# A change to a kernel

A Trainium2 kernel in raw Bass. Each change is traced through the code before it is run; then its result is given, and at the end why.

## The inputs

From the reference program:

~~~python
kernel_name = 'mk_vit_tower_cls_d2_tok_img1024_r4_f31f1c'
~~~

The reference program's inputs, by name, type and shape:

~~~text
x: float32 [16, 3, 96, 96]
cls_tok: float32 [1, 1, 256]
L0_tok_ln1_g: float32 [768]
L0_tok_ln1_b: float32 [768]
L0_tok_W_proj: float32 [768, 256]
L0_tok_b_proj: float32 [256]
L0_tok_ln2_g: float32 [256]
L0_tok_ln2_b: float32 [256]
L0_tok_cls_token: float32 [1, 1, 256]
L0_tok_pos_emb: float32 [1, 37, 256]
L0_attn_ln_gamma: float32 [256]
L0_attn_ln_beta: float32 [256]
L0_attn_W_qkv: float32 [256, 768]
L0_attn_b_qkv: float32 [768]
L0_attn_W_proj: float32 [256, 256]
L0_attn_b_proj: float32 [256]
L0_ffn_gate_w: float32 [8, 256]
L0_ffn_lb_bias: float32 [8]
L0_ffn_w1: float32 [8, 256, 256]
L0_ffn_w2: float32 [8, 256, 256]
L0_ffn_cfc: float32 [256, 256]
L0_ffn_cproj: float32 [256, 256]
L1_attn_Wq: float32 [256, 256]
L1_attn_bq: float32 [256]
L1_attn_Wk: float32 [256, 256]
L1_attn_bk: float32 [256]
L1_attn_Wv: float32 [256, 256]
L1_attn_bv: float32 [256]
L1_attn_Wo: float32 [256, 256]
L1_attn_bo: float32 [256]
L1_ffn_wg: float32 [256, 8]
L1_ffn_W1: float32 [8, 256, 1024]
L1_ffn_b1: float32 [8, 1024]
L1_ffn_W2: float32 [8, 1024, 256]
L1_ffn_b2: float32 [8, 256]
~~~

## The kernel

This version passes the check below. Parts that the changes do not touch are left out, as marked.

~~~python
import concourse.bass as bass
from concourse import mybir
from contextlib import ExitStack
from math import ceil
ALU = mybir.AluOpType
ACT = mybir.ActivationFunctionType
AX_X = mybir.AxisListType.X
F32 = mybir.dt.float32
F32R = mybir.dt.float32r
BF16 = mybir.dt.bfloat16
U32 = mybir.dt.uint32
P = 128
B = 16
T = 38
N = B * T
NT = 5
NP = NT * P
HALF = N // 2
D = 256
KC = D // P
PD = 768
PC = PD // P
H = 16
DH = D // H
HM = P // DH
NPAIR = B // 2
SLOT = 64
E = 8
CAP = int(N / E * 1.25) + 1
FF = 1024
FC = FF // P
SCALE = float(DH) ** -0.5
EPS = 1e-5
TOK_GROUPS = ((0, 2), (2, 4), (4, 5))
RING = 3
COLS = {}
_at = 0
for _name, _n in (("ln1_g", PC), ("ln1_b", PC), ("lng", KC), ("lnb", KC),
# ... lines 39 to 42 left out
NCOLS = _at
ROWS = {}
# ... lines 45 to 48 left out
NROWS = _at
def vit_kernel(nc, patches, scale_tok, shift_a, shift_b, w_patch, w_qkv, w_out, gate, w_moe, w_attn1, wg, w1, w2,
               cols, rows, b2_rows, iota_slots, ident, band, spread, upper, out):
    with ExitStack() as ctx:
        def sb(name, shape, dt=F32):
            return ctx.enter_context(nc.sbuf_tensor(name, shape, dt))
        def sem(name):
            return ctx.enter_context(nc.semaphore(name))
        def part(whole, at, shape, dt=F32):
            n = 1
            for x in shape:
                n *= x
            words = n // 2 if dt == BF16 else n
            ap = whole[:, at:at + words]
            if dt == BF16:
                ap = ap.bitcast(BF16)
            names = "abcd"[:len(shape)]
            spec = f"p ({' '.join(names)}) -> p {' '.join(names)}"
            return ap.rearrange(spec, **dict(zip(names, shape))), at + words
        ps = ctx.enter_context(nc.psum_tensor("ps", [P, 8, 512], F32))
        col = sb("col", [P, NCOLS])
        row = sb("row", [P, NROWS])
        idn = sb("idn", [P, P])
        bandm = sb("bandm", [T, HM * T], BF16)
        spreadm = sb("spreadm", [T, P], BF16)
        upperm = sb("upperm", [P, 2, P], BF16)
        onesm = sb("onesm", [P, P])
        neghalf = sb("neghalf", [P, NT])
        wo0 = sb("wo0", [P, KC, D])
        gatew = sb("gatew", [P, KC, E])
        wgw = sb("wgw", [P, KC, E])
        wat1 = sb("wat1", [P, KC, 4 * D])
        weights = sb("weights", [P, RING * (KC * FF + FC * D)])
        wmoe, _ = part(weights, 0, [E + 1, 2 * KC, D])
        fw1, at = part(weights, 0, [RING, KC, FF])
        fw2, at = part(weights, at, [RING, FC, D])
        early = sb("early", [P, PC * D + KC * 3 * D])
        wz, at = part(early, 0, [PC, D])
        wqkv0, _ = part(early, at, [KC, 3 * D])
        b2r, at = part(early, 0, [E, D])
        iota, _ = part(early, at, [E * CAP])
        values = sb("values", [P, B * HM * 2 * DH])
        vbd, _ = part(values, 0, [B, HM, 2 * DH])
# ... lines 92 to 94 left out
        zt = sb("zt", [P, NT, D])
        h = sb("h", [P, NT, D])
        hb = sb("hb", [P, NT, D])
        xn = sb("xn", [P, NT, D])
        xT = sb("xT", [P, KC, NP])
# ... lines 100 to 102 left out
        st = sb("st", [P, NT, 2, 6])
        mv = sb("mv", [P, NT, 2])
        ve = sb("ve", [P, NT])
        rstd = sb("rstd", [P, NT])
        sd = sb("sd", [P, 2, H, T])
        pe_ = sb("pe_", [P, 4, H, SLOT])
# ... lines 109 to 111 left out
        pT = sb("pT", [P, 2, HM, 2, T])
# ... lines 113 to 128 left out
        with ExitStack() as stage:
            tok, ztr, gsc, sha, shb = (stage.enter_context(nc.sbuf_tensor(n, [P, *x], F32)) for n, x in (
                ("tok", (NT, PD)), ("ztr", (PC, NP)), ("gsc", (NT, D)), ("sha", (NT, D)), ("shb", (NT, D))))
        with ExitStack() as stage:
            kbd = stage.enter_context(nc.sbuf_tensor("kbd", [P, KC, HM, N], F32))
        with ExitStack() as stage:
            xh, xl, w1h, w1l, w2h, w2l, hh, hl = (
                stage.enter_context(nc.sbuf_tensor(n, [P, *x], F32R)) for n, x in (
                    ("xh", (KC, NP)), ("xl", (KC, NP)), ("w1h", (2, KC, D)), ("w1l", (2, KC, D)),
                    ("w2h", (2, KC, D)), ("w2l", (2, KC, D)), ("hh", (2, KC, N)), ("hl", (2, KC, N))))
        with ExitStack() as stage:
            selT = stage.enter_context(nc.sbuf_tensor("selT", [CAP, E, NP], F32R))
            with ExitStack() as inner:
                th, tl, sel = (inner.enter_context(nc.sbuf_tensor(n, [P, *x], F32R)) for n, x in (
                    ("th", (NT, D)), ("tl", (NT, D)), ("sel", (NT, E * CAP))))
            with ExitStack() as inner:
                yh, yl = (inner.enter_context(nc.sbuf_tensor(n, [CAP, E, D], F32R)) for n in ("yh", "yl"))
        def c_(name, i=0, n=1):
            return col[:, COLS[name][0] + i:COLS[name][0] + i + n]
        def r_(name):
            return row[:, ROWS[name][0]:ROWS[name][1]]
        ld_tok = [sem(f"ld_tok{t}") for t in range(NT)]
        ld = {n: sem("ld_" + n) for n in ("col", "row", "b2", "iota", "idn", "masks", "wz", "tokc", "wqkv0", "wo0",
                                          "gate", "wat1")}
        ld_moe = [sem(f"ld_moe{e}") for e in range(E + 1)]
        ld_f = [sem(f"ld_f{r}") for r in range(RING)]
        consts = sem("consts")
        dve = sem("dve")
        var_ready = sem("var_ready")
        rstd_ready = sem("rstd_ready")
        pn_ready = sem("pn_ready")
        ztr_ps = sem("ztr_ps")
        ztr_ready = sem("ztr_ready")
        z_ps = sem("z_ps")
# ... lines 163 to 165 left out
        xn_ready = sem("xn_ready")
        xT_ps = sem("xT_ps")
        xT_ready = sem("xT_ready")
        xl_ready = sem("xl_ready")
        qk_ps = sem("qk_ps")
        kT_ready = sem("kT_ready")
        qT_ready = sem("qT_ready")
# ... lines 173 to 181 left out
        pT_ps = sem("pT_ps")
        pT_ready = sem("pT_ready")
        o_ps = sem("o_ps")
        oT_ready = sem("oT_ready")
        proj_ps = sem("proj_ps")
        lg_ps = sem("lg_ps")
# ... lines 188 to 199 left out
        th_ready = sem("th_ready")
        tl_ready = sem("tl_ready")
# ... lines 202 to 210 left out
        fh_ps = sem("fh_ps")
# ... lines 212 to 217 left out
        res_ready = sem("res_ready")
        stored = sem("stored")
        Y_BANKS = ((0, 1), (2, 3), (4,))
        half_slots = E * CAP // 2
        def expert(n):
            return (n - 1) % (E + 1)
        block = ctx.enter_context(nc.Block())
        @block.sync
        def _(sp):
            def load(dst, src, s):
                sp.dma_start(dst, src).then_inc(s, 16)
            for t in range(2):
                load(tok[:, t, :], patches[:, t, :], ld_tok[t])
            load(idn[:], ident, ld["idn"])
            load(col[:], cols, ld["col"])
            for t in range(2, NT):
                load(tok[:, t, :], patches[:, t, :], ld_tok[t])
            load(wz[:], w_patch, ld["wz"])
            load(row[:], rows, ld["row"])
            load(sha[:], shift_a, ld["tokc"])
            load(shb[:], shift_b, ld["tokc"])
            load(gsc[:], scale_tok, ld["tokc"])
            load(wqkv0[:], w_qkv, ld["wqkv0"])
            load(bandm[:], band, ld["masks"])
            load(spreadm[:], spread, ld["masks"])
            load(upperm[:], upper, ld["masks"])
            load(wo0[:], w_out, ld["wo0"])
            load(gatew[:], gate, ld["gate"])
            load(wgw[:], wg, ld["gate"])
            for n in range(E + 1):
                load(wmoe[:, expert(n)], w_moe[:, expert(n)], ld_moe[expert(n)])
            load(wat1[:], w_attn1, ld["wat1"])
            sp.wait_ge(w1l_ready, E + 1)
            sp.wait_ge(w2l_ready, E + 1)
            load(iota[:], iota_slots, ld["iota"])
            load(b2r[:], b2_rows, ld["b2"])
            for e in range(E):
                if e >= RING:
                    sp.wait_ge(fy_ps, e - RING + 1)
                load(fw1[:, e % RING], w1[:, e], ld_f[e % RING])
                load(fw2[:, e % RING], w2[:, e], ld_f[e % RING])
            for t in range(NT):
                n = min(P, N - t * P)
                sp.wait_ge(res_ready, t + 1)
                sp.dma_start(out[t * P:t * P + n, :], res[0:n, t, :]).then_inc(stored, 16)
            sp.wait_ge(stored, 16 * NT)
        @block.gpsimd
        def _(gp):
            gp.memset(neghalf[:], -0.5).then_inc(consts, 1)
            gp.wait_ge(consts, 1)
            n_rstd = [0]
            def rstd_step(t):
                n_rstd[0] += 1
                gp.wait_ge(var_ready, n_rstd[0])
                gp.tensor_tensor(rstd[:, t:t + 1], ve[:, t:t + 1], neghalf[:, t:t + 1], ALU.pow)\
                  .then_inc(rstd_ready, 1)
            for t in range(NT):
                rstd_step(t)
            gp.memset(qT[:, :, N:NP], 0.0).then_inc(consts, 1)
            gp.memset(oT[:, :, N:NP], 0.0).then_inc(consts, 1)
            gp.wait_ge(ld["tokc"], 48)
            for t in range(NT):
                gp.tensor_tensor(shb[:, t, :], sha[:, t, :], shb[:, t, :], ALU.add).then_inc(shift_ready, 1)
            for step in range(NT + 2):
                for lag in (2, 1, 0):
                    if 0 <= step - lag < NT:
                        rstd_step(step - lag)
            gp.memset(vbd[:], 0.0).then_inc(consts, 1)
            gp.memset(pe_[:], 0.0).then_inc(consts, 1)
            gp.memset(onesm[:], 1.0).then_inc(consts, 1)
            def add_bias(name, n):
                gp.wait_ge(h_ready, NT * n)
                for t in range(NT):
                    gp.tensor_tensor(hb[:, t, :], h[:, t, :], r_(name), ALU.add).then_inc(hb_ready, 1)
            def attention(layer):
                for m in range(KC):
                    gp.wait_ge(kT_ready, 4 * layer + 3 + m)
                    for hh_ in range(HM // 2, HM):
                        ins = gp.tensor_scalar(kbd[:, m, hh_, :], kT[:, m, :], c_("head", hh_), 1.0,
                                               ALU.mult, ALU.mult)
                    ins.then_inc(kbd_pool, 1)
                for p in range(NPAIR):
                    gp.wait_ge(rs_ready, layer * NPAIR + p + 1)
                    w = pe_[:, p % 4, :, 0:T]
                    gp.tensor_tensor(w, w, ri[:, p % 2, :].unsqueeze(2).broadcast_to([P, H, T]), ALU.mult)\
                      .then_inc(pn, 1)
            def low_part(n, k, dst, high_, high_ready, ready):
                gp.wait_ge(high_ready, n + 1)
                gp.tensor_tensor(dst[:, n % 2], wmoe[:, expert(n), k * KC:(k + 1) * KC, :],
                                 high_[:, n % 2].bitcast(F32), ALU.subtract).then_inc(ready, 1)
# ... lines 308 to 322 left out
            attention(1)
            for t in range(NT):
                rstd_step(t)
        @block.scalar
        def _(sc):
            sc.wait_ge(ld["col"], 16)
            for g, (a, b) in enumerate(TOK_GROUPS):
                for i in range(PC // 2):
                    j = g * (PC // 2) + i
# ... lines 332 to 337 left out
            def bank_of_group(g):
                a, b = TOK_GROUPS[g]
                return ps[:, g, 0:KC * (b - a) * P].rearrange("p (c n) -> p c n", c=KC)
            n_xT = [0]
            def xT_evict(kind):
                for g, (a, b) in enumerate(TOK_GROUPS):
                    n_xT[0] += 1
                    sc.wait_ge(xT_ps, n_xT[0])
                    src = bank_of_group(g)
                    if kind == "affine":
                        for c in range(KC):
                            ins = sc.activation(xT[:, c, a * P:b * P], src[:, c, :], ACT.Identity,
                                                scale=c_("lng", c), bias=c_("lnb", c))
                    else:
                        ins = sc.activation((xT if kind == "whole" else xh)[:, :, a * P:b * P], src, ACT.Copy)
                    ins.then_inc(xT_ready, 1)
            def attention(layer):
                xT_evict("whole" if layer else "affine")
                for i, (dst, name, ready) in enumerate(((kT, "bk", kT_ready), (qT, "bq", qT_ready))):
                    for half in range(2):
                        for m in range(KC):
                            n = 4 * i + 2 * half + m
                            sc.wait_ge(qk_ps, 8 * layer + n + 1)
                            sc.activation(dst[:, m, half * HALF:(half + 1) * HALF], ps[:, n, 0:HALF],
                                          ACT.Identity, bias=c_(f"{name}{layer}", m)).then_inc(ready, 1)
                for i in range(NPAIR + 4):
                    n = layer * NPAIR + i
                    if i < NPAIR:
                        sc.wait_ge(s_shifted, n + 1)
                        if i >= 4:
                            sc.wait_ge(pT_ps, n - 4 + 1)
                        elif layer == 0:
                            sc.wait_ge(consts, 6)
                        sc.activation(pe_[:, i % 4, :, 0:T], sd[:, i % 2], ACT.Exp, scale=SCALE)\
                          .then_inc(exp_ready, 1)
                    if i == 1:
                        for g in range(4):
                            sc.wait_ge(v_ps, 4 * layer + g + 1)
                            for par in range(2):
                                q = slice(par * SLOT, (par + 1) * SLOT)
                                src = ps[q, g, :].rearrange("p (b h d) -> p b h d", b=4, h=HM)
                                sc.copy(vbd[q, 4 * g:4 * g + 4, :, par * DH:(par + 1) * DH], src)\
                                  .then_inc(vbd_ready, 1)
                    if 3 <= i < NPAIR + 3:
                        sc.wait_ge(pT_ps, n - 3 + 1)
                        if i - 3 >= 2:
                            sc.wait_ge(o_ps, n - 3 - 1)
                        src = ps[:, 0:2, :].rearrange("p k (h b s) -> p (k h) b s", h=4, b=2)
                        sc.copy(pT[:, (i - 3) % 2], src[:, :, :, 0:T]).then_inc(pT_ready, 1)
                    if i >= 4:
                        p = i - 4
                        sc.wait_ge(o_ps, n - 4 + 1)
                        for m in range(KC):
                            ins = sc.activation(oT[:, m, p * 2 * T:(p + 1) * 2 * T],
                                                ps[:, 2 + p % 2, m * 2 * T:(m + 1) * 2 * T], ACT.Identity,
                                                bias=c_(f"bv{layer}", m))
                        ins.then_inc(oT_ready, 1)
            def high_part(n, k, dst, used, ready):
                if n == 0 or k == 0 and n == 1:
                    pass
                else:
                    sc.wait_ge(*used)
                sc.wait_ge(ld_moe[expert(n)], 16)
                sc.activation(dst[:, n % 2], wmoe[:, expert(n), k * KC:(k + 1) * KC, :], ACT.Copy).then_inc(ready, 1)
            attention(0)
            high_part(0, 0, w1h, None, w1h_ready)
            high_part(1, 0, w1h, None, w1h_ready)
            high_part(0, 1, w2h, None, w2h_ready)
            xT_evict("high")
            for n in range(E + 1):
                for m in range(KC):
                    sc.wait_ge(hid_ps, 2 * n + m + 1)
# ... lines 410 to 425 left out
            xT_evict("whole")
            sc.wait_ge(xn_ready, 4 * NT)
            sc.activation(th[:], xn[:], ACT.Copy).then_inc(th_ready, 1)
            sc.wait_ge(lg_ready, 2)
            sc.activation(sg[:], ga[:], ACT.Exp).then_inc(ex_ready, 1)
            for j in range(4):
                sc.wait_ge(xg_ps, j + 1)
                s = j // 2
                sc.copy(xg[:, j % 2, s * half_slots:(s + 1) * half_slots], ps[:, j, 0:half_slots])\
# ... lines 435 to 438 left out
            def high_y(e):
                sc.wait_ge(yt_ready, e + 1)
                sc.activation(yh[:, e, :], yt[0:CAP, e % 2, :], ACT.Copy).then_inc(yh_ready, 1)
# ... lines 442 to 454 left out
        def _(v):
            own = [0]
            def mark(ins):
                own[0] += 1
                ins.then_inc(dve, 1)
            def settle():
                v.wait_ge(dve, own[0])
            def done(ins):
                mark(ins)
                settle()
            n_rstd = [0]
            def next_rstd():
                n_rstd[0] += 1
                v.wait_ge(rstd_ready, n_rstd[0])
            def stats(src, t):
                settle()
                done(v.bn_stats(st[:, t, 0, :], src[:, t, :]))
                done(v.bn_aggr(mv[:, t, :], st[:, t, 0, :]))
                v.tensor_scalar(ve[:, t:t + 1], mv[:, t, 1:2], EPS, None, ALU.add).then_inc(var_ready, 1)
            def centre(dst, src, t):
                next_rstd()
                return v.tensor_scalar(dst[:, t, :], src[:, t, :], mv[:, t, 0:1], rstd[:, t:t + 1],
                                       ALU.subtract, ALU.mult)
            def patch_stats(t):
                v.wait_ge(ld_tok[t], 16)
                for k in range(2):
                    mark(v.bn_stats(st[:, t, k, :], tok[:, t, k * (PD // 2):(k + 1) * (PD // 2)]))
                settle()
                done(v.bn_aggr(mv[:, t, :], st[:, t].rearrange("p k s -> p (k s)")))
                v.tensor_scalar(ve[:, t:t + 1], mv[:, t, 1:2], EPS, None, ALU.add).then_inc(var_ready, 1)
            patch_stats(0)
            for t in range(NT):
                if t + 1 < NT:
                    patch_stats(t + 1)
                centre(tok, tok, t).then_inc(pn_ready, 1)
            v.wait_ge(ld["row"], 16)
            v.wait_ge(pn_ready, NT)
            for step in range(NT + 3):
                t = step - 3
                if 0 <= t < NT:
                    centre(xn, xn, t).then_inc(xn_ready, 1)
                t = step - 2
                if 0 <= t < NT:
                    mark(centre(xn, h, t))
                    stats(xn, t)
                t = step - 1
                if 0 <= t < NT:
                    if t == 0:
                        v.wait_ge(ld["tokc"], 48)
                    done(v.scalar_tensor_tensor(out=zt[:, t, :], in0=zt[:, t, :], scalar=mv[:, t, 0:1],
                                                in1=gsc[:, t, :], op0=ALU.subtract, op1=ALU.mult))
                    next_rstd()
                    v.wait_ge(shift_ready, t + 1)
                    v.scalar_tensor_tensor(out=h[:, t, :], in0=zt[:, t, :], scalar=rstd[:, t:t + 1],
                                           in1=shb[:, t, :], op0=ALU.mult, op1=ALU.add).then_inc(h_ready, 1)
                    v.wait_ge(h_ready, t + 1)
                    stats(h, t)
                t = step
                if t < NT:
                    v.wait_ge(z_ps, t + 1)
                    mark(v.tensor_tensor(zt[:, t, :], ps[:, (4, 5, 6, 7, 3)[t], 0:D], r_("bz"), ALU.add))
                    stats(zt, t)
            def attention(layer):
                for m in range(KC):
                    v.wait_ge(kT_ready, 4 * layer + 3 + m)
                    for hh_ in range(HM // 2):
                        ins = v.tensor_scalar(kbd[:, m, hh_, :], kT[:, m, :], c_("head", hh_), None, ALU.mult)
                    ins.then_inc(kbd_dve, 1)
                for i in range(NPAIR + 1):
                    if i < NPAIR:
                        n = layer * NPAIR + i
                        v.wait_ge(s_ps, n + 1)
                        s = ps[:, 4 + 2 * (i % 2):6 + 2 * (i % 2), 0:HM * T].rearrange("p m (h k) -> p m h k", h=HM)
                        done(v.tensor_reduce(mx[:, i % 2, :].rearrange("p (m h) -> p m h", m=KC), s, AX_X, ALU.max))
                        if i >= 2:
                            v.wait_ge(exp_ready, n - 1)
                        mb = mx[:, i % 2, :].rearrange("p (m h) -> p m h", m=KC).unsqueeze(3)
                        v.tensor_tensor(sd[:, i % 2].rearrange("p (m h) k -> p m h k", m=KC), s,
                                        mb.broadcast_to([P, KC, HM, T]), ALU.subtract).then_inc(s_shifted, 1)
                    if i >= 1:
                        p = i - 1
                        v.wait_ge(exp_ready, layer * NPAIR + p + 1)
                        done(v.tensor_reduce(rs[:, p % 2, :], pe_[:, p % 4, :, 0:T], AX_X, ALU.add))
                        if p >= 2:
                            v.wait_ge(pn, layer * NPAIR + p - 1)
                        v.reciprocal(ri[:, p % 2, :], rs[:, p % 2, :]).then_inc(rs_ready, 1)
                for step in range(NT + 1):
                    t = step
                    if t < NT:
                        v.wait_ge(proj_ps, layer * NT + t + 1)
                        v.wait_ge(hb_ready, layer * NT + t + 1)
                        mark(v.tensor_tensor(h[:, t, :], ps[:, (4, 5, 6, 7, 3)[t], 0:D], hb[:, t, :], ALU.add))
                        stats(h, t)
                    if step:
                        centre(xn, h, step - 1).then_inc(xn_ready, 1)
            attention(0)
            for g, (a, b) in enumerate(TOK_GROUPS):
                v.wait_ge(xT_ready, len(TOK_GROUPS) + g + 1)
                src = ps[:, g, 0:KC * (b - a) * P].rearrange("p (c n) -> p c n", c=KC)
                v.tensor_tensor(xl[:, :, a * P:b * P], src, xh[:, :, a * P:b * P].bitcast(F32), ALU.subtract)\
                 .then_inc(xl_ready, 1)
            bc = [P, NT, E]
            it = r_("iota").unsqueeze(1).broadcast_to(bc)
            def choices(x):
                for t in range(NT):
                    mark(v.max(m8[:, t, :], x[:, t, :]))
                settle()
                for t in range(NT):
                    mark(v.max_index(i8[:, t, :], m8[:, t, :], x[:, t, :]))
# ... lines 564 to 580 left out
            def squares(n):
                for m in range(KC):
                    v.wait_ge(relu_ready, 2 * n + m + 1)
                    done(v.tensor_tensor(hsq[:, m], rl[:, m], rl[:, m], ALU.mult))
                    v.wait_ge(hh_ready, 2 * n + m + 1)
                    if n >= 2 and m == 0:
                        v.wait_ge(y_ps, 3 * (n - 1))
                    v.tensor_tensor(hl[:, n % 2, m, :].rearrange("p (a b) -> p a b", a=2), hsq[:, m],
                                    hh[:, n % 2, m, :].rearrange("p (a b) -> p a b", a=2).bitcast(F32),
                                    ALU.subtract).then_inc(hl_ready, 1)
            def add_expert(n):
                for k, tiles in enumerate(Y_BANKS):
# ... lines 593 to 595 left out
                    for t in tiles:
# ... lines 597 to 603 left out
                        if n == E:
                            ins.then_inc(h_ready, 1)
                            v.wait_ge(h_ready, NT + t + 1)
                            stats(h, t)
                            if t:
                                centre(xn, h, t - 1).then_inc(xn_ready, 1)
                        elif t == tiles[-1]:
                            ins.then_inc(y_used, 1)
# ... lines 612 to 626 left out
            v.tensor_tensor(ohb[:], it, i8f[:, :, 0:1].broadcast_to(bc), ALU.is_equal).then_inc(oh_ready, 1)
            v.tensor_tensor(ga[:], lg[:], m8[:, :, 0:1].broadcast_to(bc), ALU.subtract).then_inc(lg_ready, 1)
            done(v.tensor_scalar(s5[:, 3, :], i8f[:, :, 0], float(CAP), -1.0, ALU.mult, ALU.add))
            v.wait_ge(th_ready, 1)
            v.tensor_tensor(tl[:], xn[:], th[:].bitcast(F32), ALU.subtract).then_inc(tl_ready, 1)
            v.wait_ge(cum_ps, 1)
            v.wait_ge(oh_ready, 1)
            done(v.tensor_tensor(gb[:], ps[:, 5, 0:NT * E].rearrange("p (t e) -> p t e", e=E), ohb[:], ALU.mult))
# ... lines 635 to 664 left out
        def _(pe):
            def product(out_ap, terms):
                for i, (w, x) in enumerate(terms):
                    ins = pe.matmul(out_ap, w, x, start=(i == 0), stop=(i == len(terms) - 1), skip_group_check=True)
                return ins
            def split_terms(w_parts, x_parts):
                (wh, wl), (xh_, xl_) = w_parts, x_parts
                return [(wh, xh_), (wh, xl_), (wl, xh_)]
            pe.wait_ge(ld["idn"], 16)
            for g, (a, b) in enumerate(TOK_GROUPS):
                pe.wait_ge(pn_ready, b)
                w = (b - a) * P
                for i in range(PC // 2):
                    j = g * (PC // 2) + i
                    if j >= 3:
                        pe.wait_ge(ztr_ready, j - 2)
                    for c in (2 * i, 2 * i + 1):
                        for t in range(a, b):
                            ins = pe.transpose(ps[:, j % 3, (c % 2) * w + (t - a) * P:(c % 2) * w + (t - a + 1) * P],
                                               tok[:, t, c * P:(c + 1) * P], idn[:])
                    ins.then_inc(ztr_ps, 1)
                if g == 0:
                    pe.wait_ge(ld["wz"], 16)
                pe.wait_ge(ztr_ready, 3 * (g + 1))
                for t in range(a, b):
                    product(ps[:, (4, 5, 6, 7, 3)[t], 0:D],
                            [(ztr[:, c, t * P:(t + 1) * P], wz[:, c, :]) for c in range(PC)]).then_inc(z_ps, 1)
            n_xn = [0]
            def xT_make():
                for g, (a, b) in enumerate(TOK_GROUPS):
                    pe.wait_ge(xn_ready, n_xn[0] * NT + b)
                    w = (b - a) * P
                    for c in range(KC):
                        for t in range(a, b):
                            ins = pe.transpose(ps[:, g, c * w + (t - a) * P:c * w + (t - a + 1) * P],
                                               xn[:, t, c * P:(c + 1) * P], idn[:])
                    ins.then_inc(xT_ps, 1)
                n_xn[0] += 1
            def xT_whole():
                pe.wait_ge(xT_ready, len(TOK_GROUPS) * n_xn[0])
            def attention(layer, w, wo, w_in, wo_in):
                xT_make()
# ... lines 707 to 771 left out
                for t in range(NT):
                    pairs = min(NPAIR, ceil((t + 1) * P / (2 * T)))
                    if t == NT - 1:
                        pairs = NPAIR
                    pe.wait_ge(oT_ready, layer * NPAIR + pairs)
                    product(ps[:, (4, 5, 6, 7, 3)[t], 0:D],
                            [(oT[:, k, t * P:(t + 1) * P], wo[:, k, :]) for k in range(KC)]).then_inc(proj_ps, 1)
            attention(0, wqkv0, wo0, ld["wqkv0"], ld["wo0"])
            xT_make()
            pe.wait_ge(ld["gate"], 32)
            def hidden(n):
                pe.wait_ge(w1h_ready, n + 1)
                pe.wait_ge(w1l_ready, n + 1)
                for m in range(KC):
                    if n:
                        pe.wait_ge(relu_ready, 2 * n - 1 + m)
                    else:
                        pe.wait_ge(xl_ready, len(TOK_GROUPS))
                    for half in range(2):
                        cs = slice(half * HALF, (half + 1) * HALF)
                        ins = product(ps[:, 2 * m + half, 0:HALF],
                                      [x for k in range(KC) for x in split_terms(
                                          (w1h[:, n % 2, k, m * P:(m + 1) * P], w1l[:, n % 2, k, m * P:(m + 1) * P]),
                                          (xh[:, k, cs], xl[:, k, cs]))])
                    ins.then_inc(hid_ps, 1)
            def outputs(n):
                pe.wait_ge(w2h_ready, n + 1)
                pe.wait_ge(w2l_ready, n + 1)
                pe.wait_ge(hl_ready, 2 * n + 2)
                for k, tiles in enumerate(Y_BANKS):
                    if n:
                        pe.wait_ge(y_used, 3 * (n - 1) + k + 1)
                    for t in tiles:
                        m = min(P, N - t * P)
                        ts = slice(t * P, t * P + m)
                        ins = product(ps[0:m, 5 + k, (t % 2) * D:(t % 2 + 1) * D],
                                      [x for c in range(KC) for x in split_terms(
                                          (hh[:, n % 2, c, ts], hl[:, n % 2, c, ts]),
                                          (w2h[:, n % 2, c, :], w2l[:, n % 2, c, :]))])
                    ins.then_inc(y_ps, 1)
            hidden(0)
            for t in range(NT):
                ins = product(ps[:, 4, t * E:(t + 1) * E],
                              [(x[:, k, t * P:(t + 1) * P].bitcast(F32), gatew[:, k, :])
                               for k in range(KC) for x in (xh, xl)])
            ins.then_inc(lg_ps, 1)
            for n in range(E + 1):
                if n < E:
                    hidden(n + 1)
                outputs(n)
            attention(1, wat1, wat1[:, :, 3 * D:4 * D], ld["wat1"], ld["wat1"])
            xT_make()
            xT_whole()
            for t in range(NT):
                ins = product(ps[:, 4, t * E:(t + 1) * E],
                              [(xT[:, k, t * P:(t + 1) * P], wgw[:, k, :]) for k in range(KC)])
            ins.then_inc(lg_ps, 1)
            pe.wait_ge(oh_ready, 1)
            for t in range(NT):
                ins = product(ps[:, 5, t * E:(t + 1) * E],
# ... lines 832 to 849 left out
                if t >= 3:
                    ins.then_inc(slotb_ps, 1)
            def up(e):
                pe.wait_ge(ld_f[e % RING], 32 * (e // RING + 1))
                pe.wait_ge(xg_ready, 2 if e == 0 else 4)
                if e >= 2:
                    pe.wait_ge(gelu_ready, 2 * (e - 1))
                for q in range(2):
                    for f in range(4 * q, 4 * q + 4):
                        ins = product(ps[:, 2 * (e % 2) + q, (f % 4) * CAP:(f % 4 + 1) * CAP],
                                      [(fw1[:, e % RING, k, f * P:(f + 1) * P], xg[:, k, e * CAP:(e + 1) * CAP])
                                       for k in range(KC)])
                    ins.then_inc(fh_ps, 1)
            def down(e):
                pe.wait_ge(gelu_ready, 2 * e + 2)
                if e >= 2:
                    pe.wait_ge(yt_ready, e - 1)
                product(ps[0:CAP, 4 + e % 2, 0:D],
                        [(hT[:, e % 2, f, :], fw2[:, e % RING, f, :]) for f in range(FC)]).then_inc(fy_ps, 1)
# ... lines 869 to 879 left out
def layouts(x, cls_tok, L0_tok_ln1_g, L0_tok_ln1_b, L0_tok_W_proj, L0_tok_b_proj, L0_tok_ln2_g, L0_tok_ln2_b,
# ... lines 881 to 887 left out
    def by_token(a):
        a = np.concatenate([a.reshape(N, -1), np.zeros((NP - N, a.shape[-1]), f32)])
        return np.ascontiguousarray(a.reshape(NT, P, -1).transpose(1, 0, 2))
    def by_row(w):
        return np.ascontiguousarray(w.reshape(-1, P, w.shape[-1]).transpose(1, 0, 2))
    def by_col(a):
        return a.reshape(-1, P).T
    def odd_even(w):
        return w.reshape(w.shape[0], H // 2, 2, DH).transpose(0, 2, 1, 3).reshape(w.shape[0], D)
# ... lines 897 to 899 left out
    scale_tok = wide.copy()
    scale_tok[:, 2:] = L0_tok_ln2_g
    shift_a = wide.copy()
    shift_a[:, 0] = cls_tok[0, 0]
    shift_a[:, 1:] = L0_tok_pos_emb[0]
    shift_b = wide.copy()
# ... lines 906 to 911 left out
    w1 = np.ascontiguousarray(L1_ffn_W1.reshape(E, KC, P, FF).transpose(2, 0, 1, 3))
    w2 = np.ascontiguousarray(L1_ffn_W2.reshape(E, FC, P, D).transpose(2, 0, 1, 3))
# ... lines 914 to 922 left out
    band = np.tile(np.where(near, 0.0, -1e30).astype(f32), (1, HM))
# ... lines 924 to 938 left out
def kernel(**inputs):
# ... lines 940 to 945 left out
    args = [nc.dram_tensor(name, a.shape, mb.dt.from_np(a.dtype), kind="ExternalInput").ap()
            for name, a in arrays.items()]
    result = nc.dram_tensor("out_0", (N, D), mb.dt.float32, kind="ExternalOutput").ap()
# ... lines 949 to 952 left out
~~~

## The check

Each version is built for the chip and then run in the instruction-level simulator with its race detector on. The run must end, and the outputs must be finite and agree with the reference within bounds. A version can fail by a data race, a semaphore race, a deadlock, NaN or inf, wrong values, a read of memory that it has not written, or a refusal by the build. The simulator fills memory that was never written with NaN and refuses most reads of bytes that still belong to an earlier tile.

## Change 1, to the kernel above

~~~diff
--- before.py
+++ after.py
@@ -32,6 +32,7 @@
 SCALE = float(DH) ** -0.5
 EPS = 1e-5
 TOK_GROUPS = ((0, 2), (2, 4), (4, 5))
+WARM = (30, 0, 0, 0)
 RING = 3
 COLS = {}
 _at = 0
@@ -74,6 +75,7 @@
         upperm = sb("upperm", [P, 2, P], BF16)
         onesm = sb("onesm", [P, P])
         neghalf = sb("neghalf", [P, NT])
+        first_use = sb("first_use", [P, 2])
         wo0 = sb("wo0", [P, KC, D])
         gatew = sb("gatew", [P, KC, E])
         wgw = sb("wgw", [P, KC, E])
@@ -148,10 +150,11 @@
         def r_(name):
             return row[:, ROWS[name][0]:ROWS[name][1]]
         ld_tok = [sem(f"ld_tok{t}") for t in range(NT)]
-        ld = {n: sem("ld_" + n) for n in ("col", "row", "b2", "iota", "idn", "masks", "wz", "tokc", "wqkv0", "wo0",
+        ld = {n: sem("ld_" + n) for n in ("col", "row", "b2", "iota", "idn", "masks", "wz", "gsc", "shift", "wqkv0", "wo0",
                                           "gate", "wat1")}
         ld_moe = [sem(f"ld_moe{e}") for e in range(E + 1)]
-        ld_f = [sem(f"ld_f{r}") for r in range(RING)]
+        ld_f1 = [sem(f"ld_f1_{r}") for r in range(RING)]
+        ld_f2 = [sem(f"ld_f2_{r}") for r in range(RING)]
         consts = sem("consts")
         dve = sem("dve")
         var_ready = sem("var_ready")
@@ -166,6 +169,7 @@
         xn_ready = sem("xn_ready")
         xT_ps = sem("xT_ps")
         xT_ready = sem("xT_ready")
+        xh_ready = sem("xh_ready")
         xl_ready = sem("xl_ready")
         qk_ps = sem("qk_ps")
         kT_ready = sem("kT_ready")
@@ -218,6 +222,7 @@
         res_ready = sem("res_ready")
         stored = sem("stored")
         Y_BANKS = ((0, 1), (2, 3), (4,))
+        Z_BANKS = (4, 5, 6, 7, 3)
         half_slots = E * CAP // 2
         def expert(n):
             return (n - 1) % (E + 1)
@@ -234,9 +239,9 @@
                 load(tok[:, t, :], patches[:, t, :], ld_tok[t])
             load(wz[:], w_patch, ld["wz"])
             load(row[:], rows, ld["row"])
-            load(sha[:], shift_a, ld["tokc"])
-            load(shb[:], shift_b, ld["tokc"])
-            load(gsc[:], scale_tok, ld["tokc"])
+            load(gsc[:], scale_tok, ld["gsc"])
+            load(sha[:], shift_a, ld["shift"])
+            load(shb[:], shift_b, ld["shift"])
             load(wqkv0[:], w_qkv, ld["wqkv0"])
             load(bandm[:], band, ld["masks"])
             load(spreadm[:], spread, ld["masks"])
@@ -253,9 +258,11 @@
             load(b2r[:], b2_rows, ld["b2"])
             for e in range(E):
                 if e >= RING:
+                    sp.wait_ge(fh_ps, 2 * (e - RING + 1))
+                load(fw1[:, e % RING], w1[:, e], ld_f1[e % RING])
+                if e >= RING:
                     sp.wait_ge(fy_ps, e - RING + 1)
-                load(fw1[:, e % RING], w1[:, e], ld_f[e % RING])
-                load(fw2[:, e % RING], w2[:, e], ld_f[e % RING])
+                load(fw2[:, e % RING], w2[:, e], ld_f2[e % RING])
             for t in range(NT):
                 n = min(P, N - t * P)
                 sp.wait_ge(res_ready, t + 1)
@@ -264,6 +271,8 @@
         @block.gpsimd
         def _(gp):
             gp.memset(neghalf[:], -0.5).then_inc(consts, 1)
+            gp.memset(onesm[:], 1.0).then_inc(consts, 1)
+            gp.memset(vbd[:], 0.0).then_inc(consts, 1)
             gp.wait_ge(consts, 1)
             n_rstd = [0]
             def rstd_step(t):
@@ -275,16 +284,14 @@
                 rstd_step(t)
             gp.memset(qT[:, :, N:NP], 0.0).then_inc(consts, 1)
             gp.memset(oT[:, :, N:NP], 0.0).then_inc(consts, 1)
-            gp.wait_ge(ld["tokc"], 48)
+            gp.memset(pe_[:], 0.0).then_inc(consts, 1)
+            gp.wait_ge(ld["shift"], 32)
             for t in range(NT):
                 gp.tensor_tensor(shb[:, t, :], sha[:, t, :], shb[:, t, :], ALU.add).then_inc(shift_ready, 1)
-            for step in range(NT + 2):
-                for lag in (2, 1, 0):
+            for step in range(NT + 1):
+                for lag in (1, 0):
                     if 0 <= step - lag < NT:
                         rstd_step(step - lag)
-            gp.memset(vbd[:], 0.0).then_inc(consts, 1)
-            gp.memset(pe_[:], 0.0).then_inc(consts, 1)
-            gp.memset(onesm[:], 1.0).then_inc(consts, 1)
             def add_bias(name, n):
                 gp.wait_ge(h_ready, NT * n)
                 for t in range(NT):
@@ -323,8 +330,12 @@
             attention(1)
             for t in range(NT):
                 rstd_step(t)
+            gp.wait_ge(th_ready, 1)
+            gp.tensor_tensor(tl[:], xn[:], th[:].bitcast(F32), ALU.subtract).then_inc(tl_ready, 1)
         @block.scalar
         def _(sc):
+            sc.wait_ge(consts, 1)
+            sc.activation(first_use[:, 0:1], neghalf[:, 0:1], ACT.Exp)
             sc.wait_ge(ld["col"], 16)
             for g, (a, b) in enumerate(TOK_GROUPS):
                 for i in range(PC // 2):
@@ -349,7 +360,9 @@
                             ins = sc.activation(xT[:, c, a * P:b * P], src[:, c, :], ACT.Identity,
                                                 scale=c_("lng", c), bias=c_("lnb", c))
                     else:
-                        ins = sc.activation((xT if kind == "whole" else xh)[:, :, a * P:b * P], src, ACT.Copy)
+                        if kind == "split":
+                            sc.activation(xh[:, :, a * P:b * P], src, ACT.Copy).then_inc(xh_ready, 1)
+                        ins = sc.activation(xT[:, :, a * P:b * P], src, ACT.Copy)
                     ins.then_inc(xT_ready, 1)
             def attention(layer):
                 xT_evict("whole" if layer else "affine")
@@ -362,6 +375,12 @@
                                           ACT.Identity, bias=c_(f"{name}{layer}", m)).then_inc(ready, 1)
                 for i in range(NPAIR + 4):
                     n = layer * NPAIR + i
+                    if 3 <= i < NPAIR + 3:
+                        sc.wait_ge(pT_ps, n - 3 + 1)
+                        if i - 3 >= 2:
+                            sc.wait_ge(o_ps, n - 3 - 1)
+                        src = ps[:, 0:2, :].rearrange("p k (h b s) -> p (k h) b s", h=4, b=2)
+                        sc.copy(pT[:, (i - 3) % 2], src[:, :, :, 0:T]).then_inc(pT_ready, 1)
                     if i < NPAIR:
                         sc.wait_ge(s_shifted, n + 1)
                         if i >= 4:
@@ -378,12 +397,6 @@
                                 src = ps[q, g, :].rearrange("p (b h d) -> p b h d", b=4, h=HM)
                                 sc.copy(vbd[q, 4 * g:4 * g + 4, :, par * DH:(par + 1) * DH], src)\
                                   .then_inc(vbd_ready, 1)
-                    if 3 <= i < NPAIR + 3:
-                        sc.wait_ge(pT_ps, n - 3 + 1)
-                        if i - 3 >= 2:
-                            sc.wait_ge(o_ps, n - 3 - 1)
-                        src = ps[:, 0:2, :].rearrange("p k (h b s) -> p (k h) b s", h=4, b=2)
-                        sc.copy(pT[:, (i - 3) % 2], src[:, :, :, 0:T]).then_inc(pT_ready, 1)
                     if i >= 4:
                         p = i - 4
                         sc.wait_ge(o_ps, n - 4 + 1)
@@ -403,7 +416,7 @@
             high_part(0, 0, w1h, None, w1h_ready)
             high_part(1, 0, w1h, None, w1h_ready)
             high_part(0, 1, w2h, None, w2h_ready)
-            xT_evict("high")
+            xT_evict("split")
             for n in range(E + 1):
                 for m in range(KC):
                     sc.wait_ge(hid_ps, 2 * n + m + 1)
@@ -428,6 +441,7 @@
             sc.activation(th[:], xn[:], ACT.Copy).then_inc(th_ready, 1)
             sc.wait_ge(lg_ready, 2)
             sc.activation(sg[:], ga[:], ACT.Exp).then_inc(ex_ready, 1)
+            sc.activation(first_use[:, 1:2], neghalf[:, 0:1], ACT.Gelu)
             for j in range(4):
                 sc.wait_ge(xg_ps, j + 1)
                 s = j // 2
@@ -466,11 +480,12 @@
             def next_rstd():
                 n_rstd[0] += 1
                 v.wait_ge(rstd_ready, n_rstd[0])
-            def stats(src, t):
+            def stats(src, t, twice=False):
                 settle()
-                done(v.bn_stats(st[:, t, 0, :], src[:, t, :]))
+                done(v.bn_stats(st[:, t, 0, :], src))
                 done(v.bn_aggr(mv[:, t, :], st[:, t, 0, :]))
-                v.tensor_scalar(ve[:, t:t + 1], mv[:, t, 1:2], EPS, None, ALU.add).then_inc(var_ready, 1)
+                a, b = (1.0 + EPS, EPS * EPS) if twice else (1.0, EPS)
+                v.tensor_scalar(ve[:, t:t + 1], mv[:, t, 1:2], a, b, ALU.mult, ALU.add).then_inc(var_ready, 1)
             def centre(dst, src, t):
                 next_rstd()
                 return v.tensor_scalar(dst[:, t, :], src[:, t, :], mv[:, t, 0:1], rstd[:, t:t + 1],
@@ -487,33 +502,25 @@
                 if t + 1 < NT:
                     patch_stats(t + 1)
                 centre(tok, tok, t).then_inc(pn_ready, 1)
-            v.wait_ge(ld["row"], 16)
-            v.wait_ge(pn_ready, NT)
-            for step in range(NT + 3):
-                t = step - 3
-                if 0 <= t < NT:
-                    centre(xn, xn, t).then_inc(xn_ready, 1)
+            v.wait_ge(ld["gsc"], 16)
+            for step in range(NT + 2):
                 t = step - 2
                 if 0 <= t < NT:
-                    mark(centre(xn, h, t))
-                    stats(xn, t)
+                    centre(xn, h, t).then_inc(xn_ready, 1)
                 t = step - 1
                 if 0 <= t < NT:
-                    if t == 0:
-                        v.wait_ge(ld["tokc"], 48)
-                    done(v.scalar_tensor_tensor(out=zt[:, t, :], in0=zt[:, t, :], scalar=mv[:, t, 0:1],
+                    done(v.scalar_tensor_tensor(out=zt[:, t, :], in0=ps[:, Z_BANKS[t], 0:D], scalar=mv[:, t, 0:1],
                                                 in1=gsc[:, t, :], op0=ALU.subtract, op1=ALU.mult))
                     next_rstd()
                     v.wait_ge(shift_ready, t + 1)
                     v.scalar_tensor_tensor(out=h[:, t, :], in0=zt[:, t, :], scalar=rstd[:, t:t + 1],
                                            in1=shb[:, t, :], op0=ALU.mult, op1=ALU.add).then_inc(h_ready, 1)
                     v.wait_ge(h_ready, t + 1)
-                    stats(h, t)
+                    stats(h[:, t, :], t, twice=True)
                 t = step
                 if t < NT:
                     v.wait_ge(z_ps, t + 1)
-                    mark(v.tensor_tensor(zt[:, t, :], ps[:, (4, 5, 6, 7, 3)[t], 0:D], r_("bz"), ALU.add))
-                    stats(zt, t)
+                    stats(ps[:, Z_BANKS[t], 0:D], t)
             def attention(layer):
                 for m in range(KC):
                     v.wait_ge(kT_ready, 4 * layer + 3 + m)
@@ -543,13 +550,13 @@
                     if t < NT:
                         v.wait_ge(proj_ps, layer * NT + t + 1)
                         v.wait_ge(hb_ready, layer * NT + t + 1)
-                        mark(v.tensor_tensor(h[:, t, :], ps[:, (4, 5, 6, 7, 3)[t], 0:D], hb[:, t, :], ALU.add))
-                        stats(h, t)
+                        mark(v.tensor_tensor(h[:, t, :], ps[:, Z_BANKS[t], 0:D], hb[:, t, :], ALU.add))
+                        stats(h[:, t, :], t)
                     if step:
                         centre(xn, h, step - 1).then_inc(xn_ready, 1)
             attention(0)
             for g, (a, b) in enumerate(TOK_GROUPS):
-                v.wait_ge(xT_ready, len(TOK_GROUPS) + g + 1)
+                v.wait_ge(xh_ready, g + 1)
                 src = ps[:, g, 0:KC * (b - a) * P].rearrange("p (c n) -> p c n", c=KC)
                 v.tensor_tensor(xl[:, :, a * P:b * P], src, xh[:, :, a * P:b * P].bitcast(F32), ALU.subtract)\
                  .then_inc(xl_ready, 1)
@@ -604,7 +611,7 @@
                         if n == E:
                             ins.then_inc(h_ready, 1)
                             v.wait_ge(h_ready, NT + t + 1)
-                            stats(h, t)
+                            stats(h[:, t, :], t)
                             if t:
                                 centre(xn, h, t - 1).then_inc(xn_ready, 1)
                         elif t == tiles[-1]:
@@ -627,8 +634,6 @@
             v.tensor_tensor(ohb[:], it, i8f[:, :, 0:1].broadcast_to(bc), ALU.is_equal).then_inc(oh_ready, 1)
             v.tensor_tensor(ga[:], lg[:], m8[:, :, 0:1].broadcast_to(bc), ALU.subtract).then_inc(lg_ready, 1)
             done(v.tensor_scalar(s5[:, 3, :], i8f[:, :, 0], float(CAP), -1.0, ALU.mult, ALU.add))
-            v.wait_ge(th_ready, 1)
-            v.tensor_tensor(tl[:], xn[:], th[:].bitcast(F32), ALU.subtract).then_inc(tl_ready, 1)
             v.wait_ge(cum_ps, 1)
             v.wait_ge(oh_ready, 1)
             done(v.tensor_tensor(gb[:], ps[:, 5, 0:NT * E].rearrange("p (t e) -> p t e", e=E), ohb[:], ALU.mult))
@@ -670,27 +675,51 @@
             def split_terms(w_parts, x_parts):
                 (wh, wl), (xh_, xl_) = w_parts, x_parts
                 return [(wh, xh_), (wh, xl_), (wl, xh_)]
+            def keep_warm(n, bank, col_):
+                for _ in range(n):
+                    pe.matmul(ps[:, bank, col_:col_ + P], onesm[:], onesm[:], start=True, stop=True,
+                              skip_group_check=True)
+            pe.wait_ge(consts, 2)
+            keep_warm(WARM[0], 0, 0)
             pe.wait_ge(ld["idn"], 16)
-            for g, (a, b) in enumerate(TOK_GROUPS):
-                pe.wait_ge(pn_ready, b)
-                w = (b - a) * P
-                for i in range(PC // 2):
-                    j = g * (PC // 2) + i
-                    if j >= 3:
-                        pe.wait_ge(ztr_ready, j - 2)
+            steps = [(g, i) for g in range(len(TOK_GROUPS)) for i in range(PC // 2)]
+            for j in range(len(steps) + 3):
+                if j >= 3:
+                    g, i = steps[j - 3]
+                    a, b = TOK_GROUPS[g]
+                    if i == 0:
+                        pe.wait_ge(ld["row"], 16)
+                        for t in range(a, b):
+                            pe.matmul(ps[:, Z_BANKS[t], 0:D], onesm[0:1, :], r_("bz")[0:1, :], start=True, stop=False,
+                                      skip_group_check=True)
+                    pe.wait_ge(ld["wz"], 16)
+                    pe.wait_ge(ztr_ready, j - 2)
+                    for t in range(a, b):
+                        for c in (2 * i, 2 * i + 1):
+                            ins = pe.matmul(ps[:, Z_BANKS[t], 0:D], ztr[:, c, t * P:(t + 1) * P], wz[:, c, :],
+                                            start=False, stop=(c == PC - 1), skip_group_check=True)
+                        if i == PC // 2 - 1:
+                            ins.then_inc(z_ps, 1)
+                if j < len(steps):
+                    g, i = steps[j]
+                    a, b = TOK_GROUPS[g]
+                    pe.wait_ge(pn_ready, b)
+                    w = (b - a) * P
                     for c in (2 * i, 2 * i + 1):
                         for t in range(a, b):
                             ins = pe.transpose(ps[:, j % 3, (c % 2) * w + (t - a) * P:(c % 2) * w + (t - a + 1) * P],
                                                tok[:, t, c * P:(c + 1) * P], idn[:])
                     ins.then_inc(ztr_ps, 1)
-                if g == 0:
-                    pe.wait_ge(ld["wz"], 16)
-                pe.wait_ge(ztr_ready, 3 * (g + 1))
-                for t in range(a, b):
-                    product(ps[:, (4, 5, 6, 7, 3)[t], 0:D],
-                            [(ztr[:, c, t * P:(t + 1) * P], wz[:, c, :]) for c in range(PC)]).then_inc(z_ps, 1)
             n_xn = [0]
-            def xT_make():
+            def logits(g, w):
+                pe.wait_ge(ld["gate"], 32)
+                pe.wait_ge(xT_ready, len(TOK_GROUPS) * n_xn[0] + g + 1)
+                for t in range(*TOK_GROUPS[g]):
+                    ins = product(ps[:, 4, t * E:(t + 1) * E],
+                                  [(xT[:, k, t * P:(t + 1) * P], w[:, k, :]) for k in range(KC)])
+                if t == NT - 1:
+                    ins.then_inc(lg_ps, 1)
+            def xT_make(gate_w=None):
                 for g, (a, b) in enumerate(TOK_GROUPS):
                     pe.wait_ge(xn_ready, n_xn[0] * NT + b)
                     w = (b - a) * P
@@ -699,6 +728,10 @@
                             ins = pe.transpose(ps[:, g, c * w + (t - a) * P:c * w + (t - a + 1) * P],
                                                xn[:, t, c * P:(c + 1) * P], idn[:])
                     ins.then_inc(xT_ps, 1)
+                    if gate_w is not None and g:
+                        logits(g - 1, gate_w)
+                if gate_w is not None:
+                    logits(len(TOK_GROUPS) - 1, gate_w)
                 n_xn[0] += 1
             def xT_whole():
                 pe.wait_ge(xT_ready, len(TOK_GROUPS) * n_xn[0])
@@ -774,11 +807,10 @@
                     if t == NT - 1:
                         pairs = NPAIR
                     pe.wait_ge(oT_ready, layer * NPAIR + pairs)
-                    product(ps[:, (4, 5, 6, 7, 3)[t], 0:D],
+                    product(ps[:, Z_BANKS[t], 0:D],
                             [(oT[:, k, t * P:(t + 1) * P], wo[:, k, :]) for k in range(KC)]).then_inc(proj_ps, 1)
             attention(0, wqkv0, wo0, ld["wqkv0"], ld["wo0"])
-            xT_make()
-            pe.wait_ge(ld["gate"], 32)
+            xT_make(gatew)
             def hidden(n):
                 pe.wait_ge(w1h_ready, n + 1)
                 pe.wait_ge(w1l_ready, n + 1)
@@ -810,22 +842,12 @@
                                           (w2h[:, n % 2, c, :], w2l[:, n % 2, c, :]))])
                     ins.then_inc(y_ps, 1)
             hidden(0)
-            for t in range(NT):
-                ins = product(ps[:, 4, t * E:(t + 1) * E],
-                              [(x[:, k, t * P:(t + 1) * P].bitcast(F32), gatew[:, k, :])
-                               for k in range(KC) for x in (xh, xl)])
-            ins.then_inc(lg_ps, 1)
             for n in range(E + 1):
                 if n < E:
                     hidden(n + 1)
                 outputs(n)
             attention(1, wat1, wat1[:, :, 3 * D:4 * D], ld["wat1"], ld["wat1"])
-            xT_make()
-            xT_whole()
-            for t in range(NT):
-                ins = product(ps[:, 4, t * E:(t + 1) * E],
-                              [(xT[:, k, t * P:(t + 1) * P], wgw[:, k, :]) for k in range(KC)])
-            ins.then_inc(lg_ps, 1)
+            xT_make(wgw)
             pe.wait_ge(oh_ready, 1)
             for t in range(NT):
                 ins = product(ps[:, 5, t * E:(t + 1) * E],
@@ -850,7 +872,7 @@
                 if t >= 3:
                     ins.then_inc(slotb_ps, 1)
             def up(e):
-                pe.wait_ge(ld_f[e % RING], 32 * (e // RING + 1))
+                pe.wait_ge(ld_f1[e % RING], 16 * (e // RING + 1))
                 pe.wait_ge(xg_ready, 2 if e == 0 else 4)
                 if e >= 2:
                     pe.wait_ge(gelu_ready, 2 * (e - 1))
@@ -861,6 +883,7 @@
                                        for k in range(KC)])
                     ins.then_inc(fh_ps, 1)
             def down(e):
+                pe.wait_ge(ld_f2[e % RING], 16 * (e // RING + 1))
                 pe.wait_ge(gelu_ready, 2 * e + 2)
                 if e >= 2:
                     pe.wait_ge(yt_ready, e - 1)
~~~

### Trace

1. The hunks in order.
 - New names: `WARM`, SBUF `first_use` [P, 2], semaphores `gsc`, `shift`, `ld_f1`, `ld_f2`, `xh_ready`, and `Z_BANKS`.
 - SP: token constants use two semaphores; fw1 and fw2 refills have separate waits.
 - Pool: the onesm, vbd and pe_ memsets move; the rstd loop loses one lag; `tl` arrives.
 - ScalarE: two dummy activations; `"split"` writes xh and xT; the pT copy moves before exp.
 - VectorE: z is read from PSUM; `twice` folds two normalizations; row, pn_ready and th_ready waits go; xl waits on xh_ready.
 - PE: warm matmuls into bank 0, the bz bias as a K=1 matmul, software-pipelined patch projection, logits inside xT_make, and two weight waits.

2. Can the `consts` counts admit a wrong reader? The Pool order is neghalf 1, onesm 2, vbd 3, qT 4, oT 5, pe_ 6. The Skill's PSUM page calls the GpSimd queue strict FIFO, but the GPSIMD reference says Pool instructions are no barrier between cores. Here each waiter uses an instruction's completion count. ScalarE needs neghalf at 1, PE needs onesm at 2, and `sc.wait_ge(consts, 6)` at i=0 precedes its vbd and pe_ writes. qT/oT padding moved from counts 2 and 3 to 4 and 5. oT's PE read follows oT_ready and therefore the 6. A PE wait for the qT padding would be in left-out lines of `attention`; none is guessed at.

3. Token constants: `gp.wait_ge(ld["shift"], 32)` is the full sum of two loads, and `v.wait_ge(ld["gsc"], 16)` of one. VectorE no longer waits for `row`, and add_bias reads it. Its h_ready comes after z_ps, which PE signals only after `pe.wait_ge(ld["row"], 16)`. The order remains.

4. Expert refills. For e=3, fw1 slot 0 waits fh_ps >= 2, both q increments of up(0). fw2 slot 0 waits fy_ps >= 1, from down(0). For e=7: fh_ps >= 10 and fy_ps >= 5, slot 1, last used by expert 4. up(7) wants ld_f1[1] >= 48, its third load; down(7) wants ld_f2[1] >= 48. Each earlier wait is satisfied before the next load can be issued, so no foreign DMA increment fills it.

5. Patch projection. There are 9 steps and j runs 0 to 11. At j=3 PE waits ztr_ready >= 1, consumes step 0, then transposes step 3 into bank 0, which that same wait freed. At j=5 it waits 3 and finishes group 0: c=4 and 5, z_ps 1 and 2. At j=11 it waits 9, finishing tile 4 with z_ps 5. Each tile owns one bank of 4, 5, 6, 7, 3; transposes use 0 to 2. By the PSUM page `start` clears bits of its own bank only, so the open groups do not disturb each other. The bias matmul is [1,128] by [1,256] from partition 0, starts each group, and onesm and row are loaded. Warm writes to bank 0 columns 0:128 come earlier on the same in-order engine.

6. Does removing `v.wait_ge(pn_ready, NT)` expose mv or rstd? Rewriting mv[:,0] follows z_ps 1, which follows pn_ready >= 2. Tile 4 follows pn_ready >= 5. Every centre on tok has ended by then.

7. The rstd sequence. VectorE emits z0; h0, z1; h1, z2; ... h4. Pool's lags (1, 0) give the same order, five steps plus a sixth for h4. Consumption is z0; h0, z1; ...; h4, ten in all. `done` protects the mv read before stats(h) replaces it, and the bn_stats input h has its h_ready wait. The z read has one PSUM input, with gsc in SBUF; this is legal. Reuse of z banks by QK comes after xn_ready for every tile.

8. The arithmetic: the second normalization has variance v/(v+eps). The product of reciprocals is (v + eps*v + eps²)^-0.5, exactly `(1.0 + EPS, EPS * EPS)`. A zero-variance row gets rstd 1e5 times zero: finite.

9. Moving the pT copy before exp: could it close a cycle? At i=3 it wants pT_ps for pair 0, which needs pn 1, rs_ready 1 and exp 0. At i=5 it wants pair 2's pT and o_ps for pair 0; pT_ready 0 came at i=3. At i=10 it wants pair 7, whose exp ran at i=7. VectorE's scores for pair i need exp only up to i-2. PE's interleaving is partly left out in `attention`; no printed wait needs exp(i) first.

10. Logits. In the gatew call n_xn is 1, so waits are 4, 5, 6 after three affine evictions; in the wgw call, 10, 11, 12. Both match xT_ready. Group 0 goes to bank 4 after xn_ready reaches 9, so VectorE has finished with proj tile 0 there. hidden(0) then takes banks 0 to 3 after logits(2) saw the last ScalarE read and xl_ready saw VectorE's. lg_ps still rises once per gate.

11. The split eviction. ScalarE reads bank g into xh, incrementing `xh_ready`, then reads bank g again into xT. VectorE now passes `v.wait_ge(xh_ready, g + 1)` and reads bank g for xl. Are those last two ordered? No printed line does so; the old xT_ready wait came after the only ScalarE read. Both are reads, the data stay intact, and PE rewrites the bank only after both. The PSUM page, however, counts simultaneous reads by two engines as a collision on silicon. Whether the simulator's detector counts a pair of reads, the Trainium skill does not say. This stays open.

12. The tl move. Pool waits th_ready, which ScalarE gives after xn_ready 20; its operands are SBUF and the F32R output matches low_part's form. th_ready depends on rstd steps already issued by Pool, so no cycle. VectorE could overwrite xn later only in left-out lines; no printed one does. The dummy activations read neghalf and write unused columns.

13. Weighing: semaphore counts, pipelined accumulation and algebra close. The riskiest new access is VectorE's xl read of bank g beside ScalarE's xT read; `xh_ready` protects the xh bytes, while nothing separates the two bank reads. It conflicts on no written byte, so a pass is the likelier forecast, with a bank conflict as the chief alternative.

Verdict before the run: it passes the check (chance of passing: 69 in 100).

### Result

The version failed with a data race.

~~~text
PsumBankConflict: PSUM bank conflict (core 0): DVE READ(ps) and the earlier Activation READ(ps) both use PSUM bank 0, partitions 0-31, and nothing orders them: the earlier instruction is Activation instruction #78 and engine DVE is only synchronized with Activation instructions through #77.
Prior Instruction I-446 : ACT Activation out=[dt.float32@xT_set:[[1280, 128], [640, 2], [1, 256]]] in=[dt.float32@ps_set:[[4096, 128], [1, 512]], 0, 1, 0] func=ActivationFunctionType.Copy  update:S[xT_ready]++1
Current Instruction I-1122 : DVE TensorTensor wait:S[xh_ready]>=1 out=[dt.float32r@xl_set:[[1280, 128], [640, 2], [1, 256]]] in=[dt.float32@ps_set:[[4096, 128], [1, 512]], dt.float32@xh_set:[[1280, 128], [640, 2], [1, 256]]] op=AluOpType.subtract  update:S[xl_ready]++1
~~~

## Trying a fix

Step 11 found it: I-446 is ScalarE's xT copy of bank 0 (Activation #78), while I-1122 is VectorE's `xl` subtraction. `xh_ready` >= 1 covers only #77, the xh copy. The repair must also wait for each group's xT copy, through `xT_ready`.

~~~diff
--- before.py
+++ after.py
@@ -558,4 +558,5 @@
             for g, (a, b) in enumerate(TOK_GROUPS):
                 v.wait_ge(xh_ready, g + 1)
+                v.wait_ge(xT_ready, len(TOK_GROUPS) + g + 1)
                 src = ps[:, g, 0:KC * (b - a) * P].rearrange("p (c n) -> p c n", c=KC)
                 v.tensor_tensor(xl[:, :, a * P:b * P], src, xh[:, :, a * P:b * P].bitcast(F32), ALU.subtract)\
~~~

The affine evictions leave xT_ready at 3, so the added waits ask for 4, 5 and 6, each given by the xT copy of the same bank. All three xl reads are then ordered. ScalarE's copies wait for no xl, so no cycle arises, and the split xT copy stays in place. The remaining risk is a second fault behind the first, likely in the reordered attention or the left-out lines. Chance of passing: 85 in 100.

The patched version passed the check.

The pass bears out the cause, and the patch cures the fault: all three groups' bank reads are now ordered. It was not run on a chip. VectorE's xl read can no longer overlap ScalarE's xT copy of the same group, while the split eviction stays. The kept `xh_ready` wait is redundant, since `xT_ready` rises after both copies on ScalarE's in-order queue. No second fault appeared.

## Why change 1 failed

The deciding rule is in the Trainium skill's PSUM page: two engines on one bank and quadrant must be ordered, reads against reads included. Before the change, ScalarE read each bank once in this eviction, and the `xT_ready` wait followed that read.

A chip would be harmed if the reads overlap: that page measured ScalarE-read with VectorE-read raising `PSUM_COLLISION`, with mostly wrong read data.

The trace in hindsight. Step 11 had the exact pair but left it open over whether the detector counts two reads. The check's list of failures names data races and no PSUM bank conflict, so only the result shows that it does. By the PSUM page's rule the pair was already a fault before the run, and a failure was the better forecast. Step 13's test, that the pair "conflicts on no written byte", is the wrong one for PSUM.

Step 11's remark that the data stay intact holds for the stored bytes only; by that page the colliding reads themselves mostly return wrong values. The printed counts recounted here agree: ztr_ready 1, 3 and 9 at j = 3, 5 and 11, logits waits 4 to 6 and 10 to 12, refill waits 10 and 5 at e=7.

To carry over. When a change adds a second read of a PSUM bank after the increment that releases another engine to read that bank, check that a wait orders that second read and the released engine's access to the same bank and quadrant, in either order, even if nobody writes. Here the released engine waits for the last read; making the second read wait until the released engine has finished would also order the pair, where it closes no cycle.
